# A change to a kernel

A Trainium2 kernel in raw Bass. Each change is traced through the code before it is run; then its result is given, and at the end why.

## The inputs

The reference program's inputs, by name, type and shape:

~~~text
x: float32 [4, 512, 256]
ctx_1024: float32 [4, 1024, 256]
mask_1x1xSxS2_ik0: int32 [1, 1, 512, 1024]
L0_attn_w_qkv: float32 [256, 3072]
L0_attn_w_o: float32 [1024, 256]
L0_attn_log_p: float32 [16, 1, 1]
L0_attn_log_a: float32 [16, 1, 1]
L0_attn_w1: float32 [32, 32]
L0_attn_b1: float32 [32]
L0_attn_w2: float32 [32, 16]
L0_attn_b2: float32 [16]
L0_xattn_Wq: float32 [256, 256]
L0_xattn_Wk: float32 [256, 256]
L0_xattn_Wv: float32 [256, 256]
L0_xattn_Wo: float32 [256, 256]
L0_xattn_bo: float32 [256]
L0_ffn_Wq: float32 [256, 512]
L0_ffn_Wk: float32 [256, 512]
L0_ffn_Ws: float32 [256, 40]
L0_ffn_Wd: float32 [256, 40]
L0_ffn_Wv: float32 [5, 256, 64]
L0_ffn_Wo: float32 [5, 64, 256]
L1_attn_W_qkv: float32 [768, 256]
L1_attn_W_o: float32 [256, 256]
L1_xattn_w_q: float32 [256, 256]
L1_xattn_b_q: float32 [256]
L1_xattn_w_k: float32 [256, 256]
L1_xattn_b_k: float32 [256]
L1_xattn_w_v: float32 [256, 256]
L1_xattn_b_v: float32 [256]
L1_xattn_w_o: float32 [256, 256]
L1_xattn_b_o: float32 [256]
L1_ffn_gate_w: float32 [32, 256]
L1_ffn_gate_bias: float32 [32]
L1_ffn_w_gate: float32 [32, 128, 256]
L1_ffn_w_up: float32 [32, 128, 256]
L1_ffn_w_down: float32 [32, 256, 128]
L1_ffn_sh_gate: float32 [256, 256]
L1_ffn_sh_up: float32 [256, 256]
L1_ffn_sh_down: float32 [256, 256]
~~~

## The kernel

This version passes the check below. Parts that the changes do not touch are left out, as marked.

~~~python
import numpy as np
import concourse.bass as bass
from concourse import mybir
from contextlib import ExitStack
F32 = mybir.dt.float32
BF16 = mybir.dt.bfloat16
I32 = mybir.dt.int32
ALU = mybir.AluOpType
ACT = mybir.ActivationFunctionType
AX = mybir.AxisListType
P = 128
B, S, DM = 4, 512, 256
NI = S // P
KD = DM // P
CTX = 1024
BANK = 512
NEG = -1e30
MASKED = -float(2 ** 30)
STAGES = "ABCDEF"
# ... lines 20 to 38 left out
    def link(self, ins):
        self.n += 1
        ins.then_inc(self.sem, 1)
        self.eng.wait_ge(self.sem, self.n)
# ... lines 43 to 45 left out
    def end(self):
        k = self.k % 3
        self.k += 1
        self.eng.drain().then_inc(self.bars[k], 1)
        self.eng.wait_ge(self.bars[k], 5)
        if self.clears:
            self.eng.sem_clear(self.bars[(k - 1) % 3])
# ... lines 53 to 60 left out
class Attn16:
    def __init__(self, name, nk, causal, masked, rope, cross):
# ... lines 63 to 78 stand in the diff
CE = Attn16("E", CTX, False, True, False, True)
CFG = {"B": CB, "D": CD, "E": CE}
QPART = [0, 0, 1, 0, 1, 2]
KPART = [0, 1, 0, 2, 1, 0]
# ... lines 83 to 85 left out
def decoder(nc, io, out, rounds=B):
    ctx = ExitStack()
    with ctx:
        def sb(name, shape, dt=F32):
            return ctx.enter_context(nc.sbuf_tensor(name, shape, dt))
# ... lines 91 to 99 left out
        ident = sb("ident", [P, P])
        identb = sb("identb", [P, P], BF16)
# ... lines 102 to 104 left out
        mneg = sb("mneg", [P, NI, CTX], BF16)
        mnegT = sb("mnegT", [P, CTX // P, S], BF16)
        live = sb("live", [P, S])
# ... lines 108 to 113 left out
        cosD = sb("cosD", [P, S])
        sinD = sb("sinD", [P, S])
# ... lines 116 to 121 stand in the diff
        selE = sb("selE", [96, NE, P], BF16)
        gateW = sb("gateW", [P, KD, NE])
# ... lines 124 to 133 left out
        ps = ctx.enter_context(nc.psum_tensor("ps", [P, 8, BANK], F32))
        bars = [ctx.enter_context(nc.semaphore(f"phase{k}")) for k in range(3)]
        setup_loaded = ctx.enter_context(nc.semaphore("setup_loaded"))
        setup_dve = ctx.enter_context(nc.semaphore("setup_dve"))
        setup_pool_sem = ctx.enter_context(nc.semaphore("setup_pool"))
# ... lines 139 to 148 left out
        ln_T = sem("ln_T")
        w_loaded = {s: sem(f"w_loaded_{s}") for s in "BCDE"}
# ... lines 151 to 170 stand in the diff
            m["nm"] = sb2("nm", [P, NI])
            m["nr"] = sb2("nr", [P, NI])
            m["nmp"] = sb2("nmp", [P, 2, NI, 3], BF16)
            m["PT"] = sb2("PT", [P, 2, 2, BANK])
# ... lines 175 to 180 stand in the diff
        qd = nc.dram_tensor("qparts", (3, 2, P, S), BF16, kind="Internal").ap()
        kd = nc.dram_tensor("kparts", (3, 2, P, CTX), BF16, kind="Internal").ap()
# ... lines 183 to 185 left out
        def W(stage, first, cols):
            return wbuf[:, slot_of[stage], first:first + cols]
        def ln_dve(dve, ch, n):
# ... lines 189 to 200 left out
            for i in range(NI):
                nc.vector.tensor_scalar(xn[:, i, :], x[:, i, :], mv[:, i, 0:1], rstd[:, i:i + 1],
                                        ALU.subtract, ALU.mult).then_inc(ln_xn, 1)
# ... lines 204 to 209 stand in the diff
                for k in range(KD):
                    last = nc.tensor.transpose(ps[:, k, i * P:(i + 1) * P], xn[:, i, k * P:(k + 1) * P], ident[:, :])
            last.then_inc(ln_tr, 1)
        def ln_act(act, n):
            act.wait_ge(ln_tr, n + 1)
            for k in range(KD):
                last = nc.scalar.activation(xnT[:, k, :], ps[:, k, :], ACT.Copy)
            last.then_inc(ln_T, 1)
# ... lines 218 to 237 stand in the diff
            ch.link(nc.gpsimd.memset(m["VP"][:, :, :, HD:HD + 1], 1.0))
            nc.gpsimd.memset(m["KS"][KR:KST, :, 0:c.nk], 1.0).then_inc(sm[c.name, "v_zero"], 1)
            for q in range(3):
                pool.wait_ge(sm[c.name, "recip"], NI * (q + 1))
                nc.gpsimd.tensor_tensor(m["ON"][:, q, :], m["OT"][:, q, :], m["rec"][:, :], ALU.mult).then_inc(sm[c.name, "o_norm"], 1)
        def a16_pe(pe, c, n):
            m = M16
            g = lambda s: sm[c.name, s]
            src = ctxT if c.cross else xnT
            nw = 4 if c.rope else 2
            wq, wk = 0, (2 if c.rope else 1) * KD * DM
            wv = nw * KD * DM
            wo = wv + KD * DM
# ... lines 251 to 283 stand in the diff
                    if s >= 2:
                        pe.wait_ge(g("s_max"), s - 1)
                    o = ps[:, s % 2, 0:w]
                    plain = not (c.causal or c.masked)
                    last = nc.tensor.matmul(o, m["QS"][0:KR, h, i * P:(i + 1) * P], m["KS"][0:KR, h, f:f + w],
                                            start=True, stop=plain)
# ... lines 290 to 314 left out
                    last = nc.tensor.matmul(o, m["KS"][0:KST, h, j * P:(j + 1) * P], m["QS"][0:KST, h, q0:S],
                                            start=True, stop=plain)
# ... lines 317 to 321 left out
            def weighted(h, u):
                gu = h * nu + u
                pe.wait_ge(g("exp"), gu + 1)
                if h % 4 == 0 and u == 0 and h:
                    pe.wait_ge(g("o_up"), h // 4)
                for e, j in enumerate(c.units[u]):
                    q0 = j * P if c.causal else 0
                    r = 32 * (h % 4)
                    last = nc.tensor.matmul(ps[r:r + 32, 6, q0:S], m["VP"][:, j, h, :], m["PT"][:, gu % 2, e, 0:S - q0],
                                            start=(j == 0), stop=(j == c.nj - 1), tile_position=(0, r))
                last.then_inc(g("pv"), 1)
# ... lines 333 to 359 left out
            for i in range(NI):
# ... lines 361 to 386 stand in the diff
                nc.scalar.activation(m["QS"][KR:KST, h, :], ps[KR:KST, 7, :], ACT.Copy).then_inc(g("m_row"), 1)
# ... lines 388 to 409 left out
        def a16_dve(dve, ch, c):
            m = M16
            g = lambda s: sm[c.name, s]
            def parts(dst, src, rest, last_sem):
                ch.link(nc.vector.tensor_copy(dst(0), src))
                ch.link(nc.vector.tensor_tensor(rest, src, dst(0), ALU.subtract))
                ch.link(nc.vector.tensor_copy(dst(1), rest))
                nc.vector.tensor_tensor(dst(2), rest, dst(1), ALU.subtract).then_inc(last_sem, 1)
# ... lines 418 to 445 stand in the diff
                    dve.wait_ge(g("den_up"), q + 1)
# ... lines 447 to 459 left out
                    ch.link(nc.vector.tensor_tensor(m["nm"][:, :], m["mx"][:, h % 2, :, 0], m["mx"][:, h % 2, :, 1], ALU.max))
                    ch.link(nc.vector.tensor_scalar(m["nm"][:, :], m["nm"][:, :], -1.0, None, ALU.mult))
                else:
                    ch.link(nc.vector.tensor_scalar(m["nm"][:, :], m["mx"][:, h % 2, :, 0], -1.0, None, ALU.mult))
# ... lines 464 to 508 left out
        CH, CW, CN = 8, 64, 5
# ... lines 510 to 533 left out
        C_Q, C_K, C_G, C_X, C_O = 0, 1024, 2048, 2208, 2848
        KT_AE = [P, P, CN * CW - 2 * P]
        def c_pe(pe, _, n, st):
# ... lines 537 to 568 left out
            def turn(s):
                pe.wait_ge(g("exp"), s + 1)
                if s >= 2:
                    pe.wait_ge(g("pt_up"), s - 1)
                for j in range(NI):
                    last = nc.tensor.transpose(ps[:, 2 + s % 2, j * P:(j + 1) * P], m["Pr"][:, s % 2, j * P:(j + 1) * P], ident[:, :])
                last.then_inc(g("tr"), 1)
            def weighted(h):
                pe.wait_ge(g("pt_up"), NI * (h + 1))
                pe.wait_ge(g("v_up"), NI)
                if h % 2 == 0 and h >= 4:
                    pe.wait_ge(g("o_up"), h // 2 - 1)
                r = CW * (h % 2)
                for j in range(NI):
                    last = nc.tensor.matmul(ps[r:r + CW, 4 + (h // 2) % 2, :], m["V"][:, j, h * CW:(h + 1) * CW], m["PT"][:, h % 2, j, :],
                                            start=(j == 0), stop=(j == NI - 1), tile_position=(0, r))
                last.then_inc(g("pv"), 1)
# ... lines 586 to 594 left out
            for s in range(CH * NI):
# ... lines 596 to 601 left out
                    back(h // 2 - 1)
# ... lines 603 to 608 stand in the diff
                if i >= 2:
# ... lines 610 to 670 left out
        def add_pair(eng, ch, q, experts, done, n=0):
# ... lines 672 to 676 left out
                ch.link(eng.tensor_tensor(t, m["at"][:, :, :].rearrange("p i (h k) -> p i h k", h=2), pick, ALU.mult))
# ... lines 678 to 709 left out
                ch.link(nc.vector.tensor_reduce(m["nm"][:, s:s + 1], ps[:, s % 2, :], AX.X, ALU.max))
                nc.vector.tensor_scalar(m["nm"][:, s:s + 1], m["nm"][:, s:s + 1], -(CW ** -0.5), None, ALU.mult).then_inc(g("negm"), 1)
# ... lines 712 to 721 left out
                    last = nc.vector.tensor_tensor(m["at"][:, i, :].rearrange("p (h k) -> p h k", h=2),
                                                   ps[:, 6 + q % 2, i * P:(i + 1) * P].rearrange("p (h k) -> p h k", h=2),
                                                   spread(m["rden"][:, i, 2 * q:2 * q + 2], 2, [P, 2, CW]), ALU.mult)
# ... lines 725 to 766 left out
        def load_ahead(sp, b, signal):
            sp.dma_start(M1["x"][:, :, :], io["x"][bass.ds(b, 1), :, :].rearrange("o (t p) d -> p (o t) d", p=P)).then_inc(signal, 16)
            sp.dma_start(M1["w"][:, :, :], io["wA"].rearrange("(k p) c -> p k c", p=P)).then_inc(signal, 16)
            sp.dma_start(M1["wo"][:, :, :], io["woA"].rearrange("(k p) c -> p k c", p=P)).then_inc(signal, 16)
# ... lines 771 to 830 left out
        def f_dve(dve, ch, n, st):
# ... lines 832 to 838 left out
                ch.link(nc.vector.tensor_tensor(f2("sb"), f2("sc"), spread(gateB[:, :], 1, [P, NI, NE]), ALU.add))
# ... lines 840 to 855 left out
                ch.link(nc.vector.tensor_reduce(m["sum"][:, :], f2("mb"), AX.X, ALU.add))
                ch.link(nc.vector.tensor_scalar(m["sum"][:, :], m["sum"][:, :], 1e-20, None, ALU.add))
# ... lines 858 to 861 left out
                ch.link(nc.vector.tensor_tensor(f2("rest"), f2("mb"), m["cp"][:, :, 0, :], ALU.subtract))
# ... lines 863 to 876 left out
            for i in range(NI):
                ch.link(nc.vector.tensor_tensor(x[:, i, :], x[:, i, :], ps[:, 6 + i // 2, (i % 2) * DM:(i % 2 + 1) * DM], ALU.add))
# ... lines 879 to 886 stand in the diff
        named("A", "rot", "qk_mm", "qk_up", "e_mm", "e_up", "out0", "out1", "out2", "out3", "cmb0", "cmb1", "fin0", "fin1", "fin2", "fin3",
# ... lines 888 to 891 left out
        def a1_mem(sb2):
            m = dict(both)
            m["qk"] = sb2("a_qk", [P, 16, S])
# ... lines 895 to 912 stand in the diff
            return scope(a1_mem), scope(a2_mem)
        spare = wbuf[:, 1, :]
# ... lines 915 to 950 stand in the diff
            pe.wait_ge(ln_T, n + 1)
            HW = AH * AW
            for e in range(16):
                if e >= 4:
                    pe.wait_ge(g("qk_up"), e - 3)
                t, kind = divmod(e, 2)
# ... lines 957 to 980 left out
            st.end()
# ... lines 982 to 988 stand in the diff
                    pe.wait_ge(g("gelu"), k - 2)
                R = SA_R[i]
                nc.tensor.matmul(ps[:, HB[k % 3], 0:R * L], w1A[:, :], m["cmb"][:, c % 2, f, q * L:(q + R) * L],
# ... lines 992 to 1018 stand in the diff
                        rhs = m["PT"][:, j, :, :].rearrange("p q (g h) -> p h g q", h=AH)[:, h]
                        o = ps[r:r + AW, 4 + t // 4, (t % 4) * P:(t % 4 + 1) * P].rearrange("p (g q) -> p g q", g=8)
                        last = nc.tensor.matmul(o, m["V"][:, j, h * AW:(h + 1) * AW], rhs, start=(j == 0), stop=(j == i), tile_position=(0, r))
                last.then_inc(g("pv"), 1)
            def project(i):
                pe.wait_ge(g("ot_up"), i + 1)
                if i:
                    pe.wait_ge(g("y_up"), i)
# ... lines 1027 to 1032 stand in the diff
                c = s - 2
                if s < NCHUNK:
                    for k in range(UNITS_TO[s], UNITS_TO[s + 1]):
                        if k + 2 < len(A_UNITS):
                            up(k + 2)
# ... lines 1038 to 1050 stand in the diff
            for e in range(16):
# ... lines 1052 to 1073 left out
            m = M2
# ... lines 1075 to 1081 stand in the diff
                            act.wait_ge(g("w2"), k - 2)
# ... lines 1083 to 1091 stand in the diff
        def a_dve(dve, ch, n, st):
            g = lambda s: sm["A", s]
            m = M1
            for e in range(16):
# ... lines 1096 to 1099 left out
                nc.vector.tensor_tensor(m["qk"][:, e, :], m["qk"][:, e, :], rot, ALU.add).then_inc(g("qk_up"), 1)
# ... lines 1101 to 1113 stand in the diff
                        nc.vector.tensor_tensor(rows, rows, ps[:, 2 + w % 2, 0:R * L], ALU.add).then_inc(g("mixed"), 1)
# ... lines 1115 to 1157 stand in the diff
            m["ahead"] = sb2("k_ahead", [P, NWIN])
# ... lines 1159 to 1168 stand in the diff
            sp.dma_start(gateB[:, :], io["gateB"].partition_broadcast(P)).then_inc(setup_loaded, 16)
# ... lines 1170 to 1184 stand in the diff
            def link(ins):
                n[0] += 1
                ins.then_inc(kt_dve, 1)
                dve.wait_ge(kt_dve, n[0])
# ... lines 1189 to 1195 left out
            nc.vector.tensor_scalar(m["kt"][:, :], m["kt"][:, :], m["e"][:, 0:1], None, ALU.mult).then_inc(kt_ready, 1)
            dve.wait_ge(kt_ready, 1)
            nc.vector.scalar_tensor_tensor(out=biasA[:, :], in0=m["kt"][:, :], scalar=m["b2"][:, 0:1], in1=m["ahead"][:, :],
                                           op0=ALU.add, op1=ALU.add)
# ... lines 1200 to 1217 left out
        SETUP_MORE.update(sp=more_sp, pool=more_pool, dve=more_dve, act=more_act)
# ... lines 1219 to 1230 left out
        def setup_pool(pool):
# ... lines 1232 to 1238 left out
            nc.gpsimd.affine_select(out=sv, in_=sv, compare_op=ALU.not_equal, fill=1.0,
                                    base=-HD, pattern=[[-32, 4], [0, 32]], channel_multiplier=1).then_inc(setup_pool_sem, 1)
            nc.gpsimd.affine_select(out=SU["cf"][:, 0, :], in_=SU["cf"][:, 0, :], compare_op=ALU.is_ge, fill=NEG,
                                    base=0, pattern=[[-1, P]], channel_multiplier=1).then_inc(setup_pool_sem, 1)
            nc.gpsimd.affine_select(out=SU["cf"][:, 1, :], in_=SU["cf"][:, 1, :], compare_op=ALU.is_ge, fill=NEG,
# ... lines 1244 to 1249 stand in the diff
            nc.vector.tensor_copy(caus[:, :], SU["cf"][:, 0, :])
            nc.vector.tensor_copy(causT[:, :], SU["cf"][:, 1, :])
            dve.wait_ge(setup_loaded, N_SETUP * 16)
            nc.vector.tensor_scalar(mneg[:, :, :], SU["mi"][:, :, :], 0.0, MASKED, ALU.is_equal, ALU.mult).then_inc(setup_dve, 1)
# ... lines 1254 to 1268 left out
            nc.tensor.matmul(ps[:, 0, :], SU["ones"][:, :], SU["dg"][:, :], start=True, stop=True).then_inc(setup_pe_sem, 1)
# ... lines 1270 to 1274 left out
        SETUP_PHASES = 3
        def load_weights(sp, s):
            sp.dma_start(W(s, 0, WIDTH[s]), io["w" + s]).then_inc(w_loaded[s], 16)
        @block.sync
# ... lines 1279 to 1289 stand in the diff
                sp.dma_start(ctxT[:, :, :], io["ctxT"][bass.ds(b, 1), :, :].rearrange("o (k p) j -> p (o k) j", p=P)).then_inc(ctx_loaded, 16)
# ... lines 1291 to 1322 left out
        def _(act):
            st = Steps(act, bars, False)
            setup_scalar(act)
            for _ in range(SETUP_PHASES):
# ... lines 1327 to 1336 stand in the diff
        @block.vector
        def _(dve):
# ... lines 1339 to 1354 left out
        def _(pe):
            st = Steps(pe, bars, False)
            setup_pe(pe)
            for _ in range(SETUP_PHASES):
# ... lines 1359 to 1368 stand in the diff
def lay_out_more(d, a, ktiles):
# ... lines 1370 to 1424 left out
def kernel(**inputs):
# ... lines 1426 to 1429 left out
    arrays, io = {}, {}
    for name, a in lay_out(inputs).items():
# ... lines 1432 to 1437 stand in the diff
~~~

## The check

Each version is built for the chip and then run in the instruction-level simulator with its race detector on. The run must end, and the outputs must be finite and agree with the reference within bounds. A version can fail by a data race, a semaphore race, a deadlock, NaN or inf, wrong values, a read of memory that it has not written, or a refusal by the build. The simulator fills memory that was never written with NaN and refuses most reads of bytes that still belong to an earlier tile. The race detector takes semaphore waits and drains, with what follows from them, as order. Queue order serves between TensorE's matmuls and transposes, except in the row-tile case below; on another engine it does not order a compute instruction's write after an earlier compute instruction's read, whatever the distance. It also counts as data races, when nothing orders them, two engines on one PSUM bank and 32-partition quadrant, reads included; two matmuls from different row tiles of one tiling mode into one bank and quadrant; and two Pool instructions in which different Q7 cores both read or both write the same 16 partitions, the cores being counted from each operand's start partition. A wait on an engine's compute instruction covers its earlier compute instructions. Most reads of SBUF or PSUM bytes last written under another tensor's name are refused, padding included.

## Change 1, to the kernel above

~~~diff
--- before.py
+++ after.py
@@ -63,16 +63,27 @@
         self.name, self.nk, self.causal, self.masked, self.rope, self.cross = name, nk, causal, masked, rope, cross
         self.nj = nk // P
         self.halves = nk // BANK
-        self.tiles = [("q", t, 0) for t in range(2)] + [("k", t, f) for t in range(2) for f in range(self.halves)]
+        if cross:
+            self.tiles = [("k", t, f) for t in range(2) for f in range(self.halves)] + [("q", 0, 0), ("q", 1, 0)]
+            self.moves = [("out", "k", 0), ("in", "k", 0), ("out", "k", 1), ("out", "q", 0), ("in", "q", 0), ("in", "k", 1),
+                          ("out", "q", 1), ("in", "q", 1)]
+        else:
+            self.tiles = [(kind, t, 0) for t in range(2) for kind in "kq"]
+            self.moves = [(way, kind, t) for t in range(2) for way in ("out", "in") for kind in "kq"]
+        self.step = 2 if rope else 1
+        self.banks_deep = 4 if cross else 6 // self.step
         if causal:
             self.s_tiles = [(i, 0, (i + 1) * P) for i in range(NI)]
             self.units = [[j] for j in range(self.nj)]
         else:
             self.s_tiles = [(i, f * BANK, BANK) for i in range(NI) for f in range(self.halves)]
             self.units = [[2 * u, 2 * u + 1] for u in range(self.nj // 2)]
+    def bank(self, e):
+        return 2 + e % 4 if self.cross else self.step * e % 6
 NH = 16
 HD = 16
 NE, NSH = 32, 2
+WARM_LN, WARM_T, WARM_STACK = 22, 6, 22
 NRING = 6
 CB = Attn16("B", CTX, False, False, False, True)
 CD = Attn16("D", S, True, False, True, False)
@@ -116,6 +127,7 @@
         boB = sb("boB", [P, DM])
         bvE = sb("bvE", [P, DM])
         boE = sb("boE", [P, DM])
+        ones = sb("ones_row", [1, P])
         bqE = sb("bqE", [P, 2])
         bkE = sb("bkE", [P, 2])
         tri = sb("tri", [P, 8, 8])
@@ -151,20 +163,19 @@
         sm = {}
         for c in CFG:
             if c in STAGES:
-                for n in ("proj", "val", "split", "v_mm", "v_up", "v_zero", "part_out", "stack_in", "s_mm", "s_max",
+                for n in ("proj", "val", "split", "v_mm", "v_up", "v_zero", "part_out", "stack_in0", "stack_in1", "s_mm", "s_max",
                           "m_parts", "m_mm", "m_row", "st_mm", "exp", "pv", "o_up", "den_mm", "den_up", "recip", "o_norm", "y_mm"):
                     sm[c, n] = sm["B", n] if c == "D" and "B" in STAGES else sem(f"{n}_{c}")
         def scope(fn):
             with ExitStack() as inner:
                 return fn(lambda name, shape, dt=F32: inner.enter_context(nc.sbuf_tensor(name, shape, dt)))
+        NVAL = 4
         def attn16_mem(sb2):
             m = {}
             m["QS"] = sb2("QS", [P, NH, S], BF16)
             m["KS"] = sb2("KS", [P, NH, CTX], BF16)
             m["VP"] = sb2("VP", [P, CTX // P, NH, 32])
-            m["QP"] = sb2("QP", [P, 3, 2, S], BF16)
-            m["KP"] = sb2("KP", [P, 3, 2, CTX], BF16)
-            m["val"] = sb2("val", [P, 2, BANK])
+            m["val"] = sb2("val", [P, NVAL, BANK])
             m["rope"] = sb2("rope", [P, BANK])
             m["rest"] = sb2("rest", [P, BANK])
             m["mx"] = sb2("mx", [P, 2, NI, 2])
@@ -175,6 +186,7 @@
             m["OT"] = sb2("OT", [P, 4, S])
             m["rec"] = sb2("rec", [P, BANK])
             m["den"] = m["rope"]
+            m.update(scope(lambda sb3: dict(QP=sb3("QP", [P, 3, 2, S], BF16), KP=sb3("KP", [P, 3, 2, CTX], BF16))))
             m["ON"] = sb2("ON", [P, 4, S])
             return m
         M16 = scope(attn16_mem)
@@ -204,6 +216,9 @@
         def ln_pool(pool, n):
             pool.wait_ge(ln_var, n + 1)
             nc.gpsimd.tensor_tensor(rstd[:, :], mv[:, :, 1], half[:, :], ALU.pow).then_inc(ln_pow, 1)
+        def keep_warm(count, bank=7):
+            for _ in range(count):
+                nc.tensor.matmul(ps[:, bank, :], identb[:, :], mneg[:, 0, 0:BANK], start=True, stop=True)
         def ln_pe(pe, n):
             for i in range(NI):
                 pe.wait_ge(ln_xn, NI * n + i + 1)
@@ -218,20 +233,20 @@
         def a16_sp(sp, c):
             m = M16
             g = lambda n: sm[c.name, n]
-            nq = 2
-            sp.wait_ge(g("split"), nq)
-            sp.dma_start(qd.rearrange("a t p n -> p (a t) n"), m["QP"][:, :, :, :].rearrange("p a t n -> p (a t) n")).then_inc(g("part_out"), 16)
-            sp.wait_ge(g("part_out"), 16)
-            for r in range(6):
-                src = qd[QPART[r]].rearrange("t (e d) n -> d (t e) n", d=HD)
-                sp.dma_start(m["QS"][HD * r:HD * r + HD, :, :], src).then_inc(g("stack_in"), 16)
-            sp.wait_ge(g("split"), len(c.tiles))
-            for a in range(3):
-                sp.dma_start(kd[a, :, :, 0:c.nk].rearrange("t p n -> p t n"), m["KP"][:, a, :, 0:c.nk]).then_inc(g("part_out"), 16)
-            sp.wait_ge(g("part_out"), 64)
-            for r in range(6):
-                src = kd[KPART[r], :, :, 0:c.nk].rearrange("t (e d) n -> d (t e) n", d=HD)
-                sp.dma_start(m["KS"][HD * r:HD * r + HD, :, 0:c.nk], src).then_inc(g("stack_in"), 16)
+            outs = 0
+            for way, kind, t in c.moves:
+                dram, parts, stack = (qd, m["QP"], m["QS"]) if kind == "q" else (kd, m["KP"], m["KS"])
+                n = S if kind == "q" else c.nk
+                if way == "out":
+                    last = max(e for e, tile in enumerate(c.tiles) if tile[:2] == (kind, t))
+                    sp.wait_ge(g("split"), last + 1)
+                    outs += 1
+                    sp.dma_start(dram[:, t, :, 0:n].rearrange("a p n -> p a n"), parts[:, :, t, 0:n]).then_inc(g("part_out"), 16)
+                    continue
+                sp.wait_ge(g("part_out"), 16 * outs)
+                for r in range(6):
+                    src = dram[(QPART if kind == "q" else KPART)[r], t, :, 0:n].rearrange("(e d) n -> d e n", d=HD)
+                    sp.dma_start(stack[HD * r:HD * r + HD, 8 * t:8 * t + 8, 0:n], src).then_inc(g(f"stack_in{t}"), 16)
         def a16_pool(pool, ch, c):
             m = M16
             ch.link(nc.gpsimd.memset(m["VP"][:, :, :, :], 0.0))
@@ -251,33 +266,55 @@
             pe.wait_ge(w_loaded[c.name], 16)
             if c.cross:
                 pe.wait_ge(ctx_loaded, 16)
-            pe.wait_ge(ln_T, n + 1)
-            step = 2 if c.rope else 1
-            nb = 6 // step
-            for e, (kind, t, f) in enumerate(c.tiles):
-                if e >= nb:
-                    pe.wait_ge(g("val"), e - nb + 1)
-                for v in range(step):
+            def project(e):
+                kind, t, f = c.tiles[e]
+                if e >= c.banks_deep:
+                    pe.wait_ge(g("val"), e - c.banks_deep + 1)
+                for v in range(c.step):
                     base = (wq if kind == "q" else wk) + v * KD * DM
                     for k in range(KD):
                         rhs = xnT[:, k, :] if kind == "q" else src[:, k, f * BANK:(f + 1) * BANK]
-                        last = nc.tensor.matmul(ps[:, (step * e + v) % 6, :], W(c.name, base + k * DM + t * P, P), rhs,
+                        last = nc.tensor.matmul(ps[:, c.bank(e) + v, :], W(c.name, base + k * DM + t * P, P), rhs,
                                                 start=(k == 0), stop=(k == KD - 1))
                 last.then_inc(g("proj"), 1)
-            for j in range(c.nj // 2):
+            def values(j):
                 if j >= 2:
                     pe.wait_ge(g("v_up"), j - 1)
                 for e in range(2):
                     jt = 2 * j + e
+                    o = ps[:, 6 + j % 2, e * DM:(e + 1) * DM]
                     for k in range(KD):
-                        last = nc.tensor.matmul(ps[:, 6 + j % 2, e * DM:(e + 1) * DM], src[:, k, jt * P:(jt + 1) * P],
-                                                W(c.name, wv + k * DM, DM), start=(k == 0), stop=(k == KD - 1))
+                        last = nc.tensor.matmul(o, src[:, k, jt * P:(jt + 1) * P],
+                                                W(c.name, wv + k * DM, DM), start=(k == 0), stop=(k == KD - 1 and not c.masked))
+                    if c.masked:
+                        last = nc.tensor.matmul(o, ones[:, :], bvE[0:1, :], start=False, stop=True)
                 last.then_inc(g("v_mm"), 1)
+            if c.cross:
+                for e in range(4):
+                    project(e)
+                ln_pe(pe, n)
+                values(0)
+                pe.wait_ge(ln_T, n + 1)
+                for e in (4, 5):
+                    project(e)
+            else:
+                keep_warm(WARM_LN)
+                ln_pe(pe, n)
+                keep_warm(WARM_T)
+                pe.wait_ge(ln_T, n + 1)
+                for e in range(4):
+                    project(e)
+                values(0)
+            for j in range(1, c.nj // 2):
+                values(j)
             pe.wait_ge(g("v_up"), c.nj // 2)
             pe.wait_ge(g("v_zero"), 1)
-            pe.wait_ge(g("stack_in"), 12 * 16)
+            pe.wait_ge(g("val"), len(c.tiles))
+            keep_warm(WARM_STACK)
             ns, nu = len(c.s_tiles), len(c.units)
             def scores(h, tiles):
+                if h % 8 == 0 and 0 in tiles:
+                    pe.wait_ge(g(f"stack_in{h // 8}"), 12 * 16)
                 for e in tiles:
                     s = h * ns + e
                     i, f, w = c.s_tiles[e]
@@ -361,26 +398,34 @@
                 pe.wait_ge(g("o_norm"), 3 + i + 1)
                 nc.tensor.matmul(ps[:, Y_BANKS[i], 0:DM], m["ON"][:, 3, i * P:(i + 1) * P],
                                  W(c.name, wo + 3 * DM, DM), start=False, stop=True).then_inc(g("y_mm"), 1)
-        def a16_act(act, c):
+        def a16_act(act, c, n):
             m = M16
             g = lambda s: sm[c.name, s]
-            step = 2 if c.rope else 1
-            if not c.rope:
-                for e, (kind, t, f) in enumerate(c.tiles):
-                    act.wait_ge(g("proj"), e + 1)
-                    if e >= 2:
-                        act.wait_ge(g("split"), e - 1)
-                    if c.masked:
-                        bias = (bqE if kind == "q" else bkE)[:, t:t + 1]
-                        nc.scalar.activation(m["val"][:, e % 2, :], ps[:, e % 6, :], ACT.Identity, bias=bias).then_inc(g("val"), 1)
-                    else:
-                        nc.scalar.activation(m["val"][:, e % 2, :], ps[:, e % 6, :], ACT.Copy).then_inc(g("val"), 1)
+            def val(e):
+                kind, t, f = c.tiles[e]
+                act.wait_ge(g("proj"), e + 1)
+                if e >= NVAL:
+                    act.wait_ge(g("split"), e - NVAL + 1)
+                o = m["val"][:, e % NVAL, :]
+                if c.masked:
+                    nc.scalar.activation(o, ps[:, c.bank(e), :], ACT.Identity, bias=(bqE if kind == "q" else bkE)[:, t:t + 1]).then_inc(g("val"), 1)
+                else:
+                    nc.scalar.activation(o, ps[:, c.bank(e), :], ACT.Copy).then_inc(g("val"), 1)
+            def values(j):
+                act.wait_ge(g("v_mm"), j + 1)
+                nc.scalar.activation(m["VP"][:, 2 * j:2 * j + 2, :, 0:HD],
+                                     ps[:, 6 + j % 2, :].rearrange("p (j h d) -> p j h d", j=2, d=HD), ACT.Copy).then_inc(g("v_up"), 1)
+            if c.cross:
+                for e in range(4):
+                    val(e)
+            ln_act(act, n)
             act.wait_ge(g("v_zero"), 1)
-            if not c.masked:
-                for j in range(c.nj // 2):
-                    act.wait_ge(g("v_mm"), j + 1)
-                    nc.scalar.activation(m["VP"][:, 2 * j:2 * j + 2, :, 0:HD],
-                                         ps[:, 6 + j % 2, :].rearrange("p (j h d) -> p j h d", j=2, d=HD), ACT.Copy).then_inc(g("v_up"), 1)
+            values(0)
+            if c.cross:
+                for e in (4, 5):
+                    val(e)
+            for j in range(1, c.nj // 2):
+                values(j)
             nu = len(c.units)
             def row(h):
                 act.wait_ge(g("m_mm"), h + 1)
@@ -418,28 +463,19 @@
             for e, (kind, t, f) in enumerate(c.tiles):
                 if c.rope:
                     dve.wait_ge(g("proj"), e + 1)
-                    b0 = (2 * e) % 6
+                    b0 = c.bank(e)
                     if e >= 1:
                         dve.wait_ge(g("split"), e)
                     ch.link(nc.vector.tensor_tensor(m["rope"][:, :], ps[:, b0 + 1, :], sinD[:, :], ALU.mult))
-                    ch.link(nc.vector.tensor_tensor(m["val"][:, e % 2, :], ps[:, b0, :], cosD[:, :], ALU.mult))
-                    nc.vector.tensor_tensor(m["val"][:, e % 2, :], m["val"][:, e % 2, :], m["rope"][:, :], ALU.add).then_inc(g("val"), 1)
+                    ch.link(nc.vector.tensor_tensor(m["val"][:, e % NVAL, :], ps[:, b0, :], cosD[:, :], ALU.mult))
+                    nc.vector.tensor_tensor(m["val"][:, e % NVAL, :], m["val"][:, e % NVAL, :], m["rope"][:, :], ALU.add).then_inc(g("val"), 1)
                 dve.wait_ge(g("val"), e + 1)
                 if c.masked and kind == "q":
-                    ch.link(nc.vector.tensor_tensor(m["val"][:, e % 2, :], m["val"][:, e % 2, :], live[:, :], ALU.mult))
+                    ch.link(nc.vector.tensor_tensor(m["val"][:, e % NVAL, :], m["val"][:, e % NVAL, :], live[:, :], ALU.mult))
                 if e >= 1:
                     dve.wait_ge(g("split"), e)
                 dst = (lambda a: m["QP"][:, a, t, :]) if kind == "q" else (lambda a: m["KP"][:, a, t, f * BANK:(f + 1) * BANK])
-                parts(dst, m["val"][:, e % 2, :], m["rest"][:, :], g("split"))
-            if c.masked:
-                dve.wait_ge(g("v_zero"), 1)
-                for j in range(c.nj // 2):
-                    dve.wait_ge(g("v_mm"), j + 1)
-                    for e in range(2):
-                        last = nc.vector.tensor_tensor(m["VP"][:, 2 * j + e, :, 0:HD],
-                                                       ps[:, 6 + j % 2, e * DM:(e + 1) * DM].rearrange("p (h d) -> p h d", d=HD),
-                                                       bvE[:, :].rearrange("p (h d) -> p h d", d=HD), ALU.add)
-                    last.then_inc(g("v_up"), 1)
+                parts(dst, m["val"][:, e % NVAL, :], m["rest"][:, :], g("split"))
             ns, nu = len(c.s_tiles), len(c.units)
             def recip(q, i):
                 if i == 0:
@@ -603,6 +639,7 @@
                 turn(s)
             weighted(CH - 1)
             back(CH // 2 - 1)
+            keep_warm(WARM_LN, bank=2)
             for i in range(NI):
                 pe.wait_ge(g("ae_dve"), DVE_E)
                 pe.wait_ge(g("ae_pool"), CN * CH // 2 - DVE_E)
@@ -879,8 +916,10 @@
         EXTRA["F"] = dict(pe=f_pe, act=f_act, dve=f_dve, pool=lambda *a: None, sp=f_sp)
         AH, AW = 16, 64
         SA_R = [4, 2, 1, 1]
-        CH_ROWS = 4
-        NCHUNK = NI * 16 // CH_ROWS
+        CH_R = [4, 4, 4, 4]
+        CHUNKS = [(i, r) for i in range(NI) for r in range(0, 16, CH_R[i])]
+        NCHUNK = len(CHUNKS)
+        CH_MAX = max(CH_R[i] * (i + 1) * P for i in range(NI))
         HB = [0, 1, 6]
         BACK = 399
         sk = [nc.dram_tensor(f"scores_kerple{i}", (2 * AH, P, (i + 1) * P), F32, kind="Internal").ap() for i in range(NI)]
@@ -895,18 +934,19 @@
             m["rot"] = sb2("a_rot", [P, 2, S])
             m["w"] = sb2("a_w", [P, KD, AC])
             m["x"] = sb2("a_x", [P, NI, DM])
+            sb2("a_apart", [P, CH_MAX * 3 // 2])
             m["Ss"] = sb2("a_Ss", [P, 4 * sum(TRI_L)])
             return m
         def a2_mem(sb2):
             m = dict(both)
             m["PT"] = sb2("a_PT", [P, NI, 16, P])
-            m["cmb"] = sb2("a_cmb", [P, 2, 2, CH_ROWS * S])
-            m["fin"] = sb2("a_fin", [P, 4, CH_ROWS * S])
+            m["cmb"] = sb2("a_cmb", [P, 2, 2, CH_MAX])
+            m["fin"] = sb2("a_fin", [P, 4, CH_MAX])
             hid2 = sb2("a_hid", [P, BANK])
             m["hid"] = [xn[:, 0:2, :].rearrange("p a c -> p (a c)"), xn[:, 2:4, :].rearrange("p a c -> p (a c)"), hid2[:, :]]
             m["OT"] = spare[:, KT_A * DM:KT_A * (DM + P)].rearrange("p (t c) -> p t c", t=KT_A)
-            m["nm"] = sb2("a_nm", [P, 4, CH_ROWS])
-            m["den"] = sb2("a_den", [P, 4, CH_ROWS])
+            m["nm"] = sb2("a_nm", [P, 4, 16])
+            m["den"] = sb2("a_den", [P, 4, 16])
             return m
         def a_mem(sb2):
             both.update(V=sb2("a_V", [P, NI, AH * AW]), wo=spare[:, 0:KT_A * DM].rearrange("p (t c) -> p t c", t=KT_A))
@@ -915,36 +955,50 @@
         both = {}
         M1, M2 = scope(a_mem)
         def chunk(n):
-            i, c = divmod(n, 4)
-            return i, c, (i + 1) * P
-        A_UNITS = [(n, f, q) for n in range(NCHUNK) for q in range(0, CH_ROWS, SA_R[n // 4]) for f in range(2)]
+            i, r = CHUNKS[n]
+            return i, r, CH_R[i], (i + 1) * P
+        A_UNITS = [(n, f, q) for n, (i, _) in enumerate(CHUNKS) for q in range(0, CH_R[i], SA_R[i]) for f in range(2)]
+        A_TURNS = [[(q, j) for q in range(0, CH_R[i], 4) for j in range(i + 1)] for i, _ in CHUNKS]
         UNITS_TO = [sum(u[0] < n for u in A_UNITS) for n in range(NCHUNK + 1)]
-        TURNS_TO = [sum(chunk(k)[0] + 1 for k in range(n)) for n in range(NCHUNK + 1)]
+        TURNS_TO = [sum(len(t) for t in A_TURNS[:n]) for n in range(NCHUNK + 1)]
+        ROWS_TO = [sum(CH_R[i] for i, _ in CHUNKS[:n]) for n in range(NCHUNK + 1)]
+        TILE_END = [max(n for n in range(NCHUNK) if CHUNKS[n][0] == i) for i in range(NI)]
+        kt_ready = ctx.enter_context(nc.semaphore("kt_ready"))
+        kt_act = ctx.enter_context(nc.semaphore("kt_act"))
+        kt_dve = ctx.enter_context(nc.semaphore("kt_dve"))
+        kt_out = ctx.enter_context(nc.semaphore("kt_out"))
+        first_loaded = ctx.enter_context(nc.semaphore("first_loaded"))
         def a_sp(sp, _, n, st):
             g = lambda s: sm["A", s]
+            def load(c):
+                i, r, R, L = chunk(c)
+                rows = sk[i].rearrange("r (f g q) j -> g r f (q j)", f=2, g=4)
+                part = slice(r * L, (r + R) * L)
+                for u in range(4):
+                    sp.dma_start(M2["cmb"][32 * u:32 * u + 32, c % 2,
+                                 :, 0:R * L], rows[u, :, :, part]).then_inc(g(f"cmb{c % 2}"), 16)
+                if c >= 4:
+                    sp.wait_ge(g("tr"), TURNS_TO[c - 3])
+                rows = sk[i][0:AH].rearrange("h (g q) j -> g h (q j)", g=8)
+                sp.dma_start(M2["fin"][:, c % 4, 0:R * L], rows[:, :, part]).then_inc(g(f"fin{c % 4}"), 16)
             for grp in range(16):
                 hq, i = divmod(grp, NI)
                 L = (i + 1) * P
+                if grp == 15:
+                    sp.wait_ge(g("out0"), 4 * 16)
+                    sp.wait_ge(kt_out, 16 * 16 * NI)
+                    load(0)
                 sp.wait_ge(g("e_up"), 8 + 4 * (grp + 1))
                 sp.dma_start(sk[i][4 * hq:4 * hq + 4].rearrange("h p j -> p h j"),
                              M1["Ss"][:, 4 * sum(TRI_L[:i]):4 * sum(TRI_L[:i + 1])].rearrange("p (h l) -> p h l", h=4)).then_inc(g(f"out{i}"), 16)
-            sp.wait_ge(g("out0"), 4 * 16)
-            for c in range(NCHUNK):
-                i, q, L = chunk(c)
-                if c == 1:
-                    for k in range(1, NI):
-                        sp.wait_ge(g(f"out{k}"), 4 * 16)
-                    st.end()
+            for c in range(1, NCHUNK):
+                if CHUNKS[c][1] == 0:
+                    sp.wait_ge(g(f"out{CHUNKS[c][0]}"), 4 * 16)
                 if c >= 2:
                     sp.wait_ge(g("w1"), UNITS_TO[c - 1])
-                rows = sk[i].rearrange("r (f g q) j -> g r f (q j)", f=2, g=4)
-                part = slice(CH_ROWS * q * L, CH_ROWS * (q + 1) * L)
-                for u in range(4):
-                    sp.dma_start(M2["cmb"][32 * u:32 * u + 32, c % 2, :, 0:CH_ROWS * L], rows[u, :, :, part]).then_inc(g(f"cmb{c % 2}"), 16)
-                if c >= 4:
-                    sp.wait_ge(g("tr"), TURNS_TO[c - 3])
-                rows = sk[i][0:AH].rearrange("h (g q) j -> g h (q j)", g=8)
-                sp.dma_start(M2["fin"][:, c % 4, 0:CH_ROWS * L], rows[:, :, part]).then_inc(g(f"fin{c % 4}"), 16)
+                load(c)
+                if c == 1:
+                    st.end()
         def a_pe(pe, _, n, st):
             g = lambda s: sm["A", s]
             m = M1
@@ -982,7 +1036,7 @@
             m = M2
             def up(k):
                 c, f, q = A_UNITS[k]
-                i, _, L = chunk(c)
+                i, _, _, L = chunk(c)
                 if k == UNITS_TO[c]:
                     pe.wait_ge(g(f"cmb{c % 2}"), 16 * 4 * (c // 2 + 1))
                 if k >= 3:
@@ -992,27 +1046,29 @@
                                  start=True, stop=True).then_inc(g("w1"), 1)
             def down(k):
                 c, f, q = A_UNITS[k]
-                i, _, L = chunk(c)
+                i, _, _, L = chunk(c)
                 w = k // 2
                 pe.wait_ge(g("gelu"), k + 1)
                 if w >= 2:
                     pe.wait_ge(g("mixed"), w - 1)
                 nc.tensor.matmul(ps[64 * f:64 * f + 64, 2 + w % 2, 0:SA_R[i] * L], w2A[:, :], m["hid"][k % 3][:, 0:SA_R[i] * L],
                                  start=True, stop=True, tile_position=(0, 64 * f)).then_inc(g("w2"), 1)
-            def turn(c, j):
-                t = TURNS_TO[c] + j
-                L = chunk(c)[2]
-                if j == 0:
+            def turn(c, k):
+                t = TURNS_TO[c] + k
+                i, r, _, L = chunk(c)
+                q0, j = A_TURNS[c][k]
+                if k == 0:
                     pe.wait_ge(g("prob"), c + 1)
                 if t >= 2:
                     pe.wait_ge(g("pt_up"), t - 1)
-                if j == 0 and c >= 4:
-                    pe.wait_ge(g("ot_up"), c // 4)
-                for q in range(CH_ROWS):
-                    last = nc.tensor.transpose(ps[:, 4 + t % 2, q * P:(q + 1) * P], m["fin"][:, c % 4, q * L + j * P:q * L + (j + 1) * P], ident[:, :])
+                if k == 0 and i and r == 0:
+                    pe.wait_ge(g("ot_up"), i)
+                for q in range(4):
+                    last = nc.tensor.transpose(ps[:, 4 + t % 2, q * P:(q + 1) * P],
+                                               m["fin"][:, c % 4, (q0 + q) * L + j * P:(q0 + q) * L + (j + 1) * P], ident[:, :])
                 last.then_inc(g("tr"), 1)
             def weighted(i):
-                pe.wait_ge(g("pt_up"), TURNS_TO[4 * (i + 1)])
+                pe.wait_ge(g("pt_up"), TURNS_TO[TILE_END[i] + 1])
                 for h in range(AH):
                     r, t = AW * (h % 2), h // 2
                     for j in range(i + 1):
@@ -1027,6 +1083,7 @@
                 for t in range(KT_A):
                     last = nc.tensor.matmul(ps[:, 7, 0:DM], m["OT"][:, t, :], m["wo"][:, t, :], start=(t == 0), stop=(t == KT_A - 1))
                 last.then_inc(g("y_mm"), 1)
+            keep_warm(WARM_STACK)
             up(0)
             up(1)
             for s in range(NCHUNK + 3):
@@ -1038,13 +1095,13 @@
                         down(k)
                 if 0 <= c < NCHUNK:
                     turn(c, 0)
-                if s % 4 == 2 and s >= 6:
-                    project(s // 4 - 1)
+                if s - 3 in TILE_END:
+                    project(TILE_END.index(s - 3))
                 if 0 <= c < NCHUNK:
-                    for j in range(1, chunk(c)[0] + 1):
-                        turn(c, j)
-                if s % 4 == 1 and s >= 5:
-                    weighted(s // 4 - 1)
+                    for k in range(1, len(A_TURNS[c])):
+                        turn(c, k)
+                if c in TILE_END:
+                    weighted(TILE_END.index(c))
         def a_act(act, _, n, st):
             g = lambda s: sm["A", s]
             m = M1
@@ -1075,7 +1132,7 @@
             for s in range(NCHUNK + 1):
                 if s < NCHUNK:
                     for k in range(UNITS_TO[s], UNITS_TO[s + 1]):
-                        i, _, L = chunk(s)
+                        i, _, _, L = chunk(s)
                         w = SA_R[i] * L
                         act.wait_ge(g("w1"), k + 1)
                         if k >= 3:
@@ -1083,9 +1140,9 @@
                         nc.scalar.activation(m["hid"][k % 3][:, 0:w], ps[:, HB[k % 3], 0:w], ACT.Gelu, bias=b1A[:, 0:1]).then_inc(g("gelu"), 1)
                 if s:
                     c = s - 1
-                    L = chunk(c)[2]
+                    _, _, R, L = chunk(c)
                     act.wait_ge(g("negm"), c + 1)
-                    for q in range(CH_ROWS):
+                    for q in range(R):
                         row = m["fin"][:, c % 4, q * L:(q + 1) * L]
                         nc.scalar.activation(row, row, ACT.Exp, bias=m["nm"][:, c % 4, q:q + 1],
                                              accum_out=m["den"][:, c % 4, q:q + 1]).then_inc(g("exp"), 1)
@@ -1101,13 +1158,24 @@
                 dve.wait_ge(g("qk_up"), e + 1)
             st.end()
             m = M2
+            def turned(c, first, end=None):
+                r = chunk(c)[1]
+                for k in range(len(A_TURNS[c]))[first:end]:
+                    t = TURNS_TO[c] + k
+                    q, j = A_TURNS[c][k]
+                    dve.wait_ge(g("tr"), t + 1)
+                    nc.vector.tensor_copy(m["PT"][:, j, r + q:r + q + 4, :],
+                                          ps[:, 4 + t % 2, :].rearrange("p (q c) -> p q c", q=4)).then_inc(g("pt_up"), 1)
             for s in range(NCHUNK + 3):
                 if s < NCHUNK:
-                    i, c4, L = chunk(s)
+                    i, r, CR, L = chunk(s)
                     R = SA_R[i]
                     slot = s % 4
                     dve.wait_ge(g(f"fin{slot}"), 16 * (s // 4 + 1))
-                    for w in range(UNITS_TO[s] // 2, UNITS_TO[s + 1] // 2):
+                    groups = range(UNITS_TO[s] // 2, UNITS_TO[s + 1] // 2)
+                    for w in groups:
+                        if w == groups[-1] and s >= 2:
+                            turned(s - 2, 0, 1)
                         q0 = A_UNITS[2 * w][2]
                         dve.wait_ge(g("w2"), 2 * w + 2)
                         rows = m["fin"][:, slot, q0 * L:(q0 + R) * L]
@@ -1115,43 +1183,42 @@
                         dve.wait_ge(g("mixed"), w + 1)
                         for q in range(q0, q0 + R):
                             row = m["fin"][:, slot, q * L:(q + 1) * L]
-                            t0 = BACK - i * P - (CH_ROWS * c4 + q)
+                            t0 = BACK - i * P - (r + q)
                             last = nc.vector.tensor_tensor(row, row, biasA[:, t0:t0 + L], ALU.add)
                         ch.link(last)
-                    ch.link(nc.vector.tensor_reduce(m["nm"][:, slot, :], m["fin"][:, slot, 0:CH_ROWS * L].rearrange("p (q l) -> p q l", q=CH_ROWS), AX.X, ALU.max))
-                    nc.vector.tensor_scalar(m["nm"][:, slot, :], m["nm"][:, slot, :], -1.0, None, ALU.mult).then_inc(g("negm"), 1)
-                if 2 <= s < NCHUNK + 2:
-                    c = s - 2
-                    i, c4, L = chunk(c)
-                    for j in range(i + 1):
-                        t = TURNS_TO[c] + j
-                        dve.wait_ge(g("tr"), t + 1)
-                        nc.vector.tensor_copy(m["PT"][:, j, CH_ROWS * c4:CH_ROWS * (c4 + 1), :],
-                                              ps[:, 4 + t % 2, :].rearrange("p (q c) -> p q c", q=CH_ROWS)).then_inc(g("pt_up"), 1)
+                    if s >= 2:
+                        turned(s - 2, 1)
+                    nm = m["nm"][:, slot, 0:CR]
+                    ch.link(nc.vector.tensor_reduce(nm, m["fin"][:, slot, 0:CR * L].rearrange("p (q l) -> p q l", q=CR), AX.X, ALU.max))
+                    nc.vector.tensor_scalar(nm, nm, -1.0, None, ALU.mult).then_inc(g("negm"), 1)
+                if NCHUNK <= s < NCHUNK + 2:
+                    turned(s - 2, 0)
                 if 1 <= s <= NCHUNK:
                     c = s - 1
-                    slot, L = c % 4, chunk(c)[2]
-                    dve.wait_ge(g("exp"), CH_ROWS * (c + 1))
-                    ch.link(nc.vector.reciprocal(m["den"][:, slot, :], m["den"][:, slot, :]))
-                    for q in range(CH_ROWS):
+                    slot = c % 4
+                    _, _, CR, L = chunk(c)
+                    dve.wait_ge(g("exp"), ROWS_TO[c + 1])
+                    ch.link(nc.vector.reciprocal(m["den"][:, slot, 0:CR], m["den"][:, slot, 0:CR]))
+                    for q in range(CR):
                         row = m["fin"][:, slot, q * L:(q + 1) * L]
                         last = nc.vector.tensor_scalar(row, row, m["den"][:, slot, q:q + 1], None, ALU.mult)
                     last.then_inc(g("prob"), 1)
-                if s % 4 == 1 and s >= 5:
-                    dve.wait_ge(g("pv"), s // 4)
-                    if s > 5:
-                        dve.wait_ge(g("y_mm"), s // 4 - 1)
+                if s - 2 in TILE_END:
+                    i = TILE_END.index(s - 2)
+                    dve.wait_ge(g("pv"), i + 1)
+                    if i:
+                        dve.wait_ge(g("y_mm"), i)
                     for f in range(2):
                         last = nc.vector.tensor_copy(m["OT"][:, 4 * f:4 * f + 4, :], ps[:, 4 + f, :].rearrange("p (t q) -> p t q", t=4))
                     last.then_inc(g("ot_up"), 1)
-                if s % 4 == 2 and s >= 6:
-                    i = s // 4 - 1
+                if s - 3 in TILE_END:
+                    i = TILE_END.index(s - 3)
                     dve.wait_ge(g("y_mm"), i + 1)
                     nc.vector.tensor_tensor(x[:, i, :], x[:, i, :], ps[:, 7, 0:DM], ALU.add).then_inc(g("y_up"), 1)
             dve.wait_ge(g("y_up"), NI)
         EXTRA["A"] = dict(pe=a_pe, act=a_act, dve=a_dve, pool=lambda pool, ch, n, st: st.end(), sp=a_sp)
         def ker_mem(sb2):
-            m = dict(pad=sb2("k_pad", [P, 9400]))
+            m = dict(above=sb2("k_above", [P, 20500]))
             for t in ("lp", "la", "b2", "e", "r"):
                 m[t] = sb2("k_" + t, [P, 2])
             m["dist"] = sb2("k_dist", [P, NWIN])
@@ -1159,10 +1226,6 @@
             m["kt"] = sb2("k_kt", [P, NWIN])
             return m
         MK = scope(ker_mem)
-        kt_ready = ctx.enter_context(nc.semaphore("kt_ready"))
-        kt_act = ctx.enter_context(nc.semaphore("kt_act"))
-        kt_dve = ctx.enter_context(nc.semaphore("kt_dve"))
-        kt_out = ctx.enter_context(nc.semaphore("kt_out"))
         N_SETUP = 21
         def more_sp(sp):
             sp.dma_start(gateW[:, :, :], io["gateW"].rearrange("(k p) e -> p k e", p=P)).then_inc(setup_loaded, 16)
@@ -1170,15 +1233,14 @@
             for t, n in ((w1A, "w1A"), (w2A, "w2A"), (b1A, "b1A"), (cosA, "cosA"), (sinA, "sinA"), (MK["lp"][:, 0:1], "lp"),
                          (MK["lp"][:, 1:2], "la"), (MK["b2"][:, 0:1], "b2"), (MK["dist"], "dist"), (MK["ahead"], "ahead")):
                 sp.dma_start(t if len(n) == 2 else t[:, :], io[n]).then_inc(setup_loaded, 16)
-            if "A" in STAGES:
-                sp.wait_ge(kt_ready, 1)
-                for i in range(NI):
-                    L = (i + 1) * P
-                    rows = sk[i][AH:2 * AH].rearrange("h (g q) j -> g h q j", g=8)
-                    for q in range(16):
-                        t0 = BACK - i * P - q
-                        sp.dma_start(rows[:, :, q, :], MK["kt"][:, t0:t0 + L]).then_inc(kt_out, 16)
-                sp.wait_ge(kt_out, 16 * 64)
+        def kerple_out(sp):
+            sp.wait_ge(kt_ready, 1)
+            for i in range(NI):
+                L = (i + 1) * P
+                rows = sk[i][AH:2 * AH].rearrange("h (g q) j -> g h q j", g=8)
+                for q in range(16):
+                    t0 = BACK - i * P - q
+                    sp.dma_start(rows[:, :, q, :], MK["kt"][:, t0:t0 + L]).then_inc(kt_out, 16)
         def more_dve(dve):
             m = MK
             n = [0]
@@ -1244,6 +1306,7 @@
                                     base=0, pattern=[[1, P]], channel_multiplier=-1).then_inc(setup_pool_sem, 1)
             SETUP_MORE["pool"](pool)
         def setup_vector(dve):
+            nc.vector.memset(ones[:, :], 1.0)
             nc.vector.memset(SU["ones"][:, :], 1.0)
             dve.wait_ge(setup_pool_sem, 8)
             nc.vector.tensor_copy(identb[:, :], ident[:, :])
@@ -1279,11 +1342,12 @@
         def _(sp):
             st = Steps(sp, bars, True)
             setup_sp(sp)
-            st.end()
-            load_ahead(sp, 0, setup_loaded)
-            sp.wait_ge(setup_loaded, 16 * (N_SETUP + 3))
-            for _ in range(1, SETUP_PHASES):
+            load_ahead(sp, 0, first_loaded)
+            sp.wait_ge(first_loaded, 3 * 16)
+            for _ in range(SETUP_PHASES):
                 st.end()
+            if "A" in STAGES:
+                kerple_out(sp)
             with sp.Fori(0, rounds) as b:
                 if ORDER:
                     load_weights(sp, ORDER[0])
@@ -1327,10 +1391,10 @@
                 st.end()
             with act.Fori(0, rounds) as b:
                 for n, s in enumerate(STAGES):
-                    ln_act(act, n)
                     if s in CFG:
-                        a16_act(act, CFG[s])
+                        a16_act(act, CFG[s], n)
                     else:
+                        ln_act(act, n)
                         EXTRA[s]["act"](act, None, n, st)
                     st.end()
                 st.end_round()
@@ -1359,10 +1423,12 @@
                 st.end()
             with pe.Fori(0, rounds) as b:
                 for n, s in enumerate(STAGES):
-                    ln_pe(pe, n)
                     if s in CFG:
                         a16_pe(pe, CFG[s], n)
                     else:
+                        keep_warm(WARM_LN)
+                        ln_pe(pe, n)
+                        keep_warm(WARM_T)
                         EXTRA[s]["pe"](pe, None, n, st)
                     st.end()
                 st.end_round()
@@ -1432,6 +1498,6 @@
         arrays[f"in_{name}"] = a
         io[name] = nc.dram_tensor(f"in_{name}", a.shape, _mybir.dt.from_np(a.dtype), kind="ExternalInput").ap()
     out = nc.dram_tensor("out_0", (B, S, DM), _mybir.dt.float32, kind="ExternalOutput").ap()
-    decoder(nc, io, out, 4)
+    decoder(nc, io, out, B)
     r = _run(nc, [arrays], core_ids=[0])
     return r.results[0]["out_0"]
~~~

### Trace

1. Hunks in order.
- `Attn16`: new `tiles`, `moves`, `step`, `banks_deep`, `bank`.
- `ones` [1, P]; semaphores `stack_in0/1`; `val` has 4 slots; `QP`/`KP` move to an inner scope whose bytes `ON` reuses.
- `keep_warm`: matmuls into bank 7 or 2.
- `a16_sp`, `a16_pe`, `a16_act`, `a16_dve`: reordered projections, values on ACT, E's bias by a K=1 matmul.
- C: `keep_warm` in bank 2.
- A: `CHUNKS`, `a_apart`, loads 0 and 1 before `st.end()`, the `out1..3` waits moved.
- A's turns rewritten through `A_TURNS`, the weighted and project conditions through `TILE_END`.
- `ker_mem` padding, `kerple_out` after setup, `first_loaded`, stage-start reordering.

2. Cross projections. `bank(e)` = 2 + e%4, so e=0..3 use banks 2..5; e=4 uses bank 2 after `val` >= 1 and e=5 uses bank 3 after `val` >= 2. LN transposes use banks 0 and 1, values 6 and 7. For D, e=0 uses banks 0,1 after `ln_T`; e=3 returns to 0,1 after `val` >= 1 (banks_deep 3). D's value tiles use 6 and 7. These banks are protected.

3. `val` slots. ACT at e=4 writes slot 0 after `split` >= 1, which DVE posts after its last read of slot 0. In D, DVE writes and reads the slots itself, with `split` waits. Closed. Does E lose its value bias? `ones` is set by DVE in setup, and bvE row 0 is added with start=False in the same group after the k=0 matmul set the bits. The value is right.

4. `keep_warm`. `identb` and `mneg` are written in setup. Bank 7 before the scores: PE has waited `v_up` >= nj//2, so ACT's read of bank 7 is over. Bank 2 in C: `weighted(CH - 1)` waited `pt_up` >= 32, so both transpose banks have been read. No collision there.

5. `moves`. For B, tiles are k(0,0), k(0,1), k(1,0), k(1,1), q0, q1. "out k0" waits `split` >= 2, "out k1" 4, "out q0" 5, "out q1" 6. The "in" moves wait 16, 48, 48 and 64, and 16*outs is always the sum of all DMAs issued, so each such wait is exact. `stack_in0` collects 6 for k and 6 for q, 12*16, and `stack_in1` likewise. The counts agree.

6. `QP`/`KP` against `ON`. The inner scope closes before `ON` is allocated, so `ON` begins at `QP`'s start. `QP` takes 3*2*512*2 = 6144 bytes and `ON` 4*512*4 = 8192. `ON[:, 0]` is bytes 0..2047, which is `QP[:, 0, 0:2]`, t=1 included. Pool writes `ON[:, 0]` after `recip` >= 4, the first four heads. Is DMA "out q1", which reads `QP[:, :, 1]`, finished by then? PE waits `stack_in0` at head 0 and `stack_in1` only at head 8. `stack_in0` follows `part_out` >= 48 in B, with "out q1" not yet issued. DVE has made the parts before any `recip`, but that orders the writes of QP, not the DMA's read. Heads 0 to 3 therefore give no wait that covers the "out q1" read. If the q=0 denominator is issued after `scores` of head 8 it would be covered, and those lines are left out. The printed `weighted` waits `o_up` >= 1 already at h=4, so the quad's output is taken about then, four heads early. A probable read/write race between DMA and Pool stays open.

7. Stage A memory, in floats from the scope's start. V is 4096, `qk` 8192, `rot` 1024, then `w` = 2*AC. AC is unprinted; `above` = 20500 must clear x's end while `load_ahead` now runs beside the MK work. With AC = 3072 x ends at 4096+8192+1024+6144+1024 = 20480, just below 20500. Then `a_apart` is 20480..23552 and `Ss` 23552..28672. M2: PT 4096..12288, `cmb` 12288..20480, `fin` 20480..28672, hid2 from 28672.

8. Loads 0 and 1. `fin` slot 0 uses 20480..20992, slot 1 22528..23040, both inside `a_apart`; `cmb` lands on `rot` and `w`, whose readers precede `e_up` >= 68. The MK source is covered by the `kt_out` wait of 1024. These early loads are safe.

9. Loads 2 and 3. `fin` slot 2 is 24576..25088. `Ss` part i=1 is 24064..25088, the source of group 13's DMA (hq=3). The old code waited `out1`, `out2` and `out3` = 64 before `st.end()`. The new code waits `out1` only when `CHUNKS[c][1] == 0` and i=1, at c=4. `load(2)` waits `w1` >= `UNITS_TO[1]` = 2, which shows load 0's `cmb` arrived, not group 13's DMA. Does issuing both on the sync queue order them? The Trainium skill, DMA page, says nothing but the completion semaphore orders two DMAs. SP's drain in `st.end()` waits for the engine, and that page says the full semaphore count is what marks a DMA's data landed.

10. `load(3)`: slot 3 is 26624..27136. `Ss` part i=3 begins at 23552+512+1024+1536 = 26624, group 15's source, and `out3` is waited only at c=12. The same hole. If AC were 5120, hid2 would lie inside `Ss` part i=1 and ACT's Gelu would meet it, so the finding does not hang on AC alone.

11. Remaining indices. `TILE_END` = [3, 7, 11, 15]: weighted at s=5, project at s=6, as before. `turned(s - 2, 0, 1)` waits `tr`, which PE issues in the same step after `down`s for earlier units; PE's turn needs `prob` of c, given by DVE at s-1. No cycle appears. `ROWS_TO[c + 1]` is 4(c+1). These agree.

12. Weighing. The removed `out` waits leave a DMA reading `Ss` beside a DMA writing `fin`, in every round; the `ON` overlay adds a probable second race. Both are unordered accesses to SBUF. Values might well come out right by timing, but the detector looks for order. The forecast is a data race; what remains uncertain is unseen ACT waits and the unprinted AC.

Verdict before the run: it fails with a data race (chance of passing: 18 in 100).

### Result

The version passed the check.

## Why change 1 passed

A near version produced NaN or inf:

~~~text
output 0 (4, 512, 256): relative error nan (under 2e-2 is asked for); farthest at (2, 0, 0): nan for -5.296749591827393; 262144 of 524288 elements are not finite
~~~

From that version to this one:

~~~diff
--- before.py
+++ after.py
@@ -1499,5 +1499,5 @@
         io[name] = nc.dram_tensor(f"in_{name}", a.shape, _mybir.dt.from_np(a.dtype), kind="ExternalInput").ap()
     out = nc.dram_tensor("out_0", (B, S, DM), _mybir.dt.float32, kind="ExternalOutput").ap()
-    decoder(nc, io, out, 2)
+    decoder(nc, io, out, B)
     r = _run(nc, [arrays], core_ids=[0])
     return r.results[0]["out_0"]
~~~

Outputs for every batch need `decoder(nc, io, out, B)` with `B = 4`. `Fori(0, rounds)` takes one batch per round. The near version ran 2 rounds, so batches 2 and 3 of `out_0` stayed unwritten: 2*512*256 = 262144 elements are not finite, starting at (2, 0, 0). The old argument was already 4, so this line changes no value.

The riskiest new access is stage A's early loads. `load(2)` and `load(3)` write `fin` slots over `Ss` (taking AC = 3072, which is not printed), while the waits for `out1` to `out3` now come later. Two chains can order them. `load(2)` waits `w1` >= `UNITS_TO[1]` = 2. `up(0)` needs `cmb0`, filled by `load(0)`, which is issued after group 13. `load(3)` waits `w1` >= 4, and `up(2)` needs `cmb1`, filled by `load(1)`, issued after group 15. The check's rule is that semaphore waits, with what follows from them, count as order. That these chains are what closed the pair is likely but not shown, since no run isolates it. The skill's DMA page says completion is not FIFO per issuing engine, so the pass does not settle the chip.

The trace in hindsight. Steps 9 and 10 went wrong. They read `sp.wait_ge(g("w1"), UNITS_TO[c - 1])` as showing only that `cmb` arrived, then applied the chip's DMA rule to the checker. The printed order, `load(0)` between groups 14 and 15 and `load(1)` after 15, puts groups 13 and 15 before the loads that `w1` follows. Step 10's "The same hole" is likewise unfounded for the checker, though it stays a fair doubt on a chip.

Step 6 called a race on `ON` over `QP` probable without a printed order between the q=0 `recip` and head 8's `stack_in1` wait. The pass shows the detector found none; the printed lines do not show which wait closes it. Step 12 ranked both as likely faults. No step checked the last hunk, the round count, which the near version breaks.

To carry over. When explicit waits on earlier DMAs are moved in a change like this, follow each remaining wait back to the DMA it rests on and check that it was issued after the earlier DMA on the same queue and uses at least the same SDMA engines, keeping the chip's DMA completion rule as a separate question. Check also that the round count covers every batch of the output.
